# A change to a kernel

A Trainium2 kernel in raw Bass. Each change is traced through the code before it is run; then its result is given, and at the end why.

## The inputs

From the reference program:

~~~python
kernel_name = 'mk_seq_postln_d1_jaxref_r8_d91f28'
~~~

The reference program's inputs, by name, type and shape:

~~~text
L0_attn_x: float32 [8, 512, 256]
L0_attn_w_qkv: float32 [256, 768]
L0_attn_w_out: float32 [256, 256]
L0_ffn_gate_w: float32 [16, 256]
L0_ffn_gate_b: float32 [16]
L0_ffn_w1: float32 [16, 176, 256]
L0_ffn_b1: float32 [16, 176]
L0_ffn_w2: float32 [16, 256, 176]
L0_ffn_b2: float32 [16, 256]
L0_ffn_w3: float32 [16, 176, 256]
L0_ffn_b3: float32 [16, 176]
L0_ffn_ws1: float32 [352, 256]
L0_ffn_bs1: float32 [352]
L0_ffn_ws2: float32 [256, 352]
L0_ffn_bs2: float32 [256]
L0_ffn_ws3: float32 [352, 256]
L0_ffn_bs3: float32 [352]
~~~

## The kernel

This version passes the check below. Parts that the changes do not touch are left out, as marked.

~~~python
from contextlib import ExitStack
import numpy as np
import concourse.bass as bass
from concourse import mybir
P = 128
B, S, D = 8, 512, 256
HEADS, HD = 16, 16
E, H, HS, TOP_K = 16, 176, 352, 6
KD = D // P
QT = S // P
GH = 4
NG = HEADS // GH
# ... lines 13 to 18 left out
T_ALL = B * S
PAY = 276
ID_COL = D + E
CAP = T_ALL + P
UNUSED_ROW = E * CAP
PAD_RUNS = 16
BLOCKS = 207
UNROLL = 8
LAST_BLOCKS = BLOCKS % UNROLL
HK = H // 2
UP, W2_AT = 2 * H, 4 * H
W_COLS = W2_AT + 2 * D
W_E = 2 * W_COLS
BIAS_AT, BIAS_K, DOWN_K = 96, 98, 100
ST = 3
# ... lines 34 to 40 stand in the diff
MASKED = -1e30
TAKEN = -3.0e38
TWO_ONES = float(np.array([0x3F803F80], np.uint32).view(np.float32)[0])
# ... lines 44 to 49 left out
assert SF % ST_BANKS == 0
# ... lines 51 to 59 left out
MISC = {
    (0, 0): "m", (0, 1): "q0", (0, 2): "k0", (0, 3): "v0", (0, 4): "v1", (0, 5): "q1", (0, 6): "k1", (0, 7): "t0",
    (1, 1): "t1", (1, 2): "m", (1, 4): "p0", (1, 5): "p1",
    (2, 1): "m", (2, 4): "x0", (2, 5): "x1",
# ... lines 64 to 96 left out
QK = NEXT_BATCH[:4]
BATCH_BEFORE = ("t0", "t1", "p0", "p1", "x0", "x1", "r", "d")
# ... lines 99 to 107 left out
SCATTERS_LAST.update({(1, s): 1 for s in (0, 2, 3, 4, 5)})
SCATTERS_LAST.update({(2, s): 1 for s in (0, 1, 2, 3, 6, 7)})
SCATTERS_LAST.update({(3, 0): 1, (3, 1): 1, (3, 2): 2, (3, 3): 1, (3, 4): 2})
# ... lines 111 to 126 stand in the diff
LATE_W_AT = {3: ((0, 0),), 4: ((0, 1),), 7: ((1, 0),), 8: ((1, 1),), 11: ((2, 0),), 12: ((2, 1),), 15: ((3, 0), (3, 1))}
LATE_LOAD_AT = {5: 0, 8: 1, 12: 2, 15: 3}
# ... lines 129 to 139 stand in the diff
def fills_of(g, s):
    done = sum(FILLS_OF_SUB[g][:s])
    return tuple(range(done, done + FILLS_OF_SUB[g][s]))
# ... lines 143 to 145 left out
    first, last = isinstance(b, int) and b == 0, isinstance(b, int) and b == B - 1
    if first and stage in BATCH_BEFORE:
        return False
    return not (last and (stage in NEXT_BATCH or (stage == "m" and g == NG - 1)))
# ... lines 150 to 162 left out
assert len(MISC) % 2 == 0
def epilogue_fill(stage):
    return fill_of(FILLS_BEFORE_EPILOGUE + EPILOGUE.index(stage) + 1)
def postln_layer(nc, xT, x, wqk, wv, wo, gw, gb, ws, we, b13, b2s, out):
# ... lines 167 to 172 left out
    def sem(name):
        return ctx.enter_context(nc.semaphore(name))
    def sb(name, shape, dt=fp32, where=ctx):
        return where.enter_context(nc.sbuf_tensor(name, shape, dt))
    def sa(name, shape, dt=fp32):
        return sb(name, shape, dt, phase_a)
    with ctx:
# ... lines 180 to 241 left out
        before = sa("before", [P, P], bf16)
# ... lines 243 to 267 left out
        w_raw = [sb(f"w_raw{n}", [P, W_COLS], where=phase_w) for n in range(2)]
# ... lines 269 to 274 left out
        sb("raw_end", [P, 2 * W_COLS - 4 * KD * P * 2 - 2 * H])
        late_raw = sb("late_raw", [P, W_COLS], where=phase_l)
        phase_l.close()
        hidden = [sb(f"hidden{n}", [P, HT_TOK]) for n in range(2)]
        h_hi = [sb(f"h_hi{n}", [P, HT_TOK], f32r) for n in range(2)]
        h_lo = [sb(f"h_lo{n}", [P, HT_TOK], f32r) for n in range(2)]
        X1T = [sb(f"x1T_{n}", [P, 2, KD, HT_TOK], f32r) for n in range(2)]
        w_shared = sb("ws_hi_lo", [P, ST, 2, 6, P], f32r)
        W = [w_shared[:, :, n] for n in range(2)]
        z_sb = [sb(f"z_sb{n}", [P, HALF, D], where=phase_z) for n in range(2)]
        x1T_raw = [sb(f"x1T_raw{n}", [P, KD, HT_TOK], where=phase_z) for n in range(2)]
        phase_z.close()
        y_sb = [sb(f"y_sb{n}", [P, D]) for n in range(4)]
        xb = [sb(f"xb{n}", [P, PAY]) for n in range(4)]
# ... lines 289 to 300 stand in the diff
        st = [psum[:, n, :] for n in range(ST_BANKS)]
        sm = [psum[:, n, :] for n in (2, 4, 5)]
# ... lines 303 to 307 left out
        y_ps = [psum[:, 4 + n, :] for n in range(2)]
        xt_ps = [psum[:, n, :] for n in (2, 6)]
        ht_ps = [psum[:, n, :] for n in (3, 7)]
# ... lines 311 to 360 left out
        passed_pool = sem("passed_pool")
# ... lines 362 to 374 left out
        late_loaded = [sem(f"late_loaded{n}") for n in range(len(x1T_late))]
# ... lines 376 to 378 left out
        h_hi_done = sem("h_hi_done")
        h_lo_done = sem("h_lo_done")
        down_done = sem("down_done")
        z_done = sem("z_done")
        z_stored = [sem(f"z_stored{n}") for n in range(2)]
# ... lines 384 to 396 left out
        y_full = sem("y_full")
        y_out = sem("y_out")
# ... lines 399 to 411 stand in the diff
        LAST = B - 1
        STEPS_R = 11
# ... lines 414 to 419 stand in the diff
        def raw_x1T(hc):
            if hc == HC1 + 1:
                return X1T[hc % 2][:, 1].bitcast(fp32), x1T_loaded[hc % 2], 16 * (hc // 2 + 1)
            if hc < HC1 + 1:
                return x1T_raw[hc % 2], x1T_loaded[hc % 2], 16 * (hc // 2 + 1)
            return x1T_late[hc - HC1 - 2], late_loaded[hc - HC1 - 2], 16
        def rows_of(flat, hc):
            rows = flat[hc * HT_TOK:hc * HT_TOK + HT_TOK]
            if hc == HC1 + 1:
                return rows.rearrange("(q p) d -> p q d", p=P)
            return rows.rearrange("(p q) d -> p q d", q=HALF)
        def in_order(src, dst, hc):
            if hc == HC1 + 1:
                return src[:], dst
            return (src[:].rearrange("p k (t q) -> p k q t", q=HALF), dst.rearrange("p k (q t) -> p k q t", q=HALF))
        def split_x1_of(T):
            if T // ST + 1 == HC1:
                return HC1 if T % ST == 0 else None
            return T // ST + 1 if T % ST == 1 and T // ST + 1 < HALVES else None
        def tokens_of(rows, t):
            return rows[t * S:t * S + S].rearrange("(q p) d -> p q d", p=P)
        def settle(eng, passed):
            eng.sem_inc(passed, 1)
        def moved(j0, k):
            return j0 + (k // UNROLL) * UNROLL, k % UNROLL
        def by_blocks(eng, body):
            for turn in range(LATE_TURNS):
                body(UNROLL * turn, turn == 0, False)
            with eng.Fori(0, BLOCKS // UNROLL - LATE_TURNS) as turn:
                body(UNROLL * turn + LATE_TURNS * UNROLL, False, False)
            body(BLOCKS - LAST_BLOCKS, False, True)
# ... lines 451 to 459 stand in the diff
            sp.dma_start(xT_raw[:], xT[0]).then_inc(xT_loaded, 16)
            sp.dma_start(wv_raw, wv).then_inc(w_loaded, 16)
# ... lines 462 to 464 left out
            def load_stack(nb, par, half):
                stacks = ((stack_q[par], Q_BLOCKS), (stack_k[par], K_BLOCKS))
                for n, part in ((0, 0), (1, 0), (0, 1), (0, 2), (1, 1), (1, 2)):
# ... lines 468 to 470 left out
                    bank, count = fill_of(tile + 1) if nb == 0 else fill_no(nb - 1, key_of(QK[tile]))
                    ready, value = ((misc_free[bank], count), (part_m_done, 4 * nb + tile + 1),
# ... lines 473 to 530 left out
            def load_x1T(hc):
                buf, loaded, _ = raw_x1T(hc)
                sp.wait_ge(x1_stored, STORED * (hc // 2 + 2))
                sp.dma_start(buf[:], x1T_of(hc)).then_inc(loaded, 16)
# ... lines 535 to 544 left out
            def store_pads():
                sp.wait_ge(pads_set, 16)
                sp.wait_ge(pad_rows_done, 1)
                for e in range(0, E, 4):
# ... lines 549 to 551 left out
                    for n, r in enumerate(rows):
                        tiles, pads = TILES_TO_PADS
                        sp.wait_ge(down_done, PADS_FROM + (e + n) * tiles // pads)
# ... lines 555 to 565 left out
            def load_late_w(m):
                if m == 0:
                    sp.wait_ge(down_done, T1)
# ... lines 569 to 571 left out
            def load_blocks(j0, first, last):
# ... lines 573 to 577 left out
                if first:
# ... lines 579 to 581 left out
                    sp.wait_ge(x1T_lo_done, HC1 + 1)
                for k in range(blocks_of(last)):
                    if not (first and k < 4):
                        sp.wait_ge(xt_full, j0 + (k - 3))
                        sp.wait_ge(xb_used, j0 + (k - 3))
# ... lines 587 to 597 stand in the diff
            sp.dma_start(bias[:], b13).then_inc(small_loaded, 16)
            sp.dma_start(b2_rows[:], b2s).then_inc(small_loaded, 16)
            load_stack(0, 0, 0)
# ... lines 601 to 605 left out
            late = T_ALL + P - HC1 * HT_TOK
            sp.dma_start(z_d[HC1 * HT_TOK:T_ALL + P].rearrange("(q p) d -> p q d", p=P),
                         b2_rows[:].unsqueeze(1).to_broadcast([P, late // P, D])).then_inc(z_set, 16)
            sp.dma_start(x1_d[T_ALL:T_ALL + P], b2_rows[:]).then_inc(z_set, 16)
# ... lines 610 to 612 left out
            sp.dma_start(pads_d, pad_block[:]).then_inc(pads_set, 16)
            for b in range(B):
                iteration(b, b % 2)
# ... lines 616 to 624 stand in the diff
                    load_final(i, src, dst)
# ... lines 626 to 633 stand in the diff
            def fill(no, banks=shared):
                bank, count = no
                pe.wait_ge(misc_free[bank], count - 1)
# ... lines 637 to 644 left out
            def scores_for_max(G, par, g, f):
# ... lines 646 to 651 left out
                for i, h in enumerate(heads):
# ... lines 653 to 809 left out
            def epilogue(t):
# ... lines 811 to 815 left out
                for stage in EPILOGUE_AT.get(t, ()):
                    misc_stage(B, 0, stage, fill(epilogue_fill(stage), shared_late), LAST % 2)
            def shared_up(T):
                t, hc, n = T % ST, T // ST, bank_of(T)
# ... lines 820 to 823 left out
                if T in (T1, T1 + 1):
                    pe.wait_ge(hb_done, BLOCKS - 1 + T - T1)
                elif T >= 2:
                    pe.wait_ge(hidden_done, T - 1)
                src = X1T[hc % 2]
                for i in range(2):
                    last = three_pass(uv_ps[n][:, i * HT_TOK:(i + 1) * HT_TOK], lambda a, k: W[a][:, t, 2 * i + k, :],
                                      lambda b, k: src[:, b, k, :])
                last.then_inc(uv_tile_full, 1)
            def shared_down(T):
                t, hc, n = T % ST, T // ST, bank_of(T)
# ... lines 835 to 846 stand in the diff
            def block_tables():
                pe.wait_ge(table_step, TABLE_STEPS)
# ... lines 849 to 853 left out
            def x_rows(j0, k):
                pe.wait_ge(xb_loaded[k % 4], 4 * j0 + 16 * (k // 4 + 1))
                for d in range(KD):
                    last = nc.tensor.transpose(xt_ps[k % 2][:, d * P:d * P + P], xb[k % 4][:, d * P:d * P + P], ident[:])
                last.then_inc(xt_full, 1)
            def block_up(j0, k, at, first):
# ... lines 860 to 862 left out
                else:
                    pe.wait_ge(hidden_done, T1 - 1 + k)
                pe.wait_ge(x_lo_done, j0 + (k + 1))
                nc.tensor.matmul(uv, select[0:BIAS_K, :], w_flat[0:BIAS_K, bass.ds(at + W_COLS + W2_AT, UP)],
# ... lines 867 to 881 left out
            def block_down(j0, k, at, early):
# ... lines 883 to 885 left out
                else:
                    pe.wait_ge(z_done, HC1 - 1 + k)
# ... lines 888 to 896 left out
                last.then_inc(y_full, 1)
            def blocks(j0, first, last):
# ... lines 899 to 905 left out
                count = blocks_of(last)
# ... lines 907 to 939 left out
            end, k = BLOCKS - LAST_BLOCKS, LAST_BLOCKS - 1
# ... lines 941 to 951 left out
        def _(act):
# ... lines 953 to 964 left out
            def split_w(i):
# ... lines 966 to 976 left out
                else:
# ... lines 978 to 980 left out
                    copy(w_all[:, e, 0, W2_AT:W_COLS], w_raw[i % 2][:, W2_AT:W_COLS], row_mask[:, 0:1]).then_inc(
# ... lines 982 to 988 left out
            def misc_stage(b, g, stage, no, misc=None):
# ... lines 990 to 992 left out
                bank, count = no
                act.wait_ge(misc_full[bank], count)
# ... lines 995 to 1075 left out
            for n, stage in enumerate(PROLOGUE[:-1]):
                misc_stage(-1, 0, stage, fill_of(n + 1), PROLOGUE_BANKS[n])
                if n == K_BY_ACT:
                    bank, count = fill_of(n + 1)
                    act.wait_ge(misc_free[bank], count)
# ... lines 1081 to 1095 left out
            def silu(T):
                n = bank_of(T)
                act.wait_ge(uv_tile_full, T + 1)
                if T >= 2:
                    act.wait_ge(h_lo_done, T - 1)
                nc.scalar.activation(hidden[n][:], uv_ps[n][:, 0:HT_TOK], ACT.Silu,
                                     bias=bias[:, 0, T % ST:T % ST + 1]).then_inc(gated_done, 1)
            def high(T):
                act.wait_ge(hidden_done, T + 1)
                if T >= 2:
                    act.wait_ge(down_done, T - 1)
                copy(h_hi[bank_of(T)][:], hidden[bank_of(T)][:]).then_inc(h_hi_done, 1)
            def high_x(j0, k, early):
# ... lines 1109 to 1111 left out
                copy(xb_hi[k % 2][:], xt_ps[k % 2][:, 0:D].rearrange("p (d t) -> p d t", d=KD)).then_inc(x_hi_done, 1)
            def high_h(j0, k, early):
                act.wait_ge(ht_full, j0 + (k + 1))
                if not (early and k < 2):
                    act.wait_ge(y_full, j0 + (k - 1))
                elif k == 0:
                    act.wait_ge(hb_ones, 2)
                copy(hb_hi[k % 2][0:HK], ht_ps[k % 2][0:HK, 0:D].rearrange("p (d t) -> p d t", d=KD)).then_inc(
# ... lines 1120 to 1125 left out
            def weigh(j0, k, early):
                act.wait_ge(y_full, j0 + (k + 1))
                act.wait_ge(combine_done, j0 + (k + 1))
                if not (early and k < 4):
# ... lines 1130 to 1136 stand in the diff
                e = W_ORDER[W_FRONT - ST + m]
                if half == 0:
# ... lines 1139 to 1149 left out
                else:
                    copy(w_all[:, e, 0, W2_AT:W_COLS], late_raw[:, W2_AT:W_COLS], row_mask[:, 0:1]).then_inc(
                        late_w_hi, 1)
            def blocks(j0, first, last):
                for k in range(blocks_of(last)):
# ... lines 1155 to 1158 left out
                    if not (last and k == LAST_BLOCKS - 1):
                        high_x(*moved(j0, k + 1), first)
                    block_silu(j0, k, first)
                    if first and k < 2:
                        store_z(HC1 - 2 + k)
                    if first and k == 2:
                        load_x1T(HC1 + 1)
                    for m, half in LATE_W_AT.get(j0 + k, ()) if isinstance(j0, int) else ():
                        split_late_w(m, half)
# ... lines 1168 to 1174 stand in the diff
            act.wait_ge(small_loaded, 32)
            def load_x1T(hc):
                buf, loaded, _ = raw_x1T(hc)
                act.wait_ge(x1_stored, STORED * (hc // 2 + 2))
                act.wait_ge(x1T_lo_done, hc - 1)
                if hc == HC1 + 1:
                    act.wait_ge(uv_tile_full, T1)
                act.dma_start(buf[:], x1T_of(hc)).then_inc(loaded, 16)
# ... lines 1183 to 1185 left out
            def store_z(hc):
                act.wait_ge(z_done, hc + 1)
                act.dma_start(rows_of(z_d, hc), z_sb[hc % 2][:]).then_inc(z_stored[hc % 2], 16)
# ... lines 1189 to 1192 left out
            for T in range(T1):
                if T == SOFTMAX_TILE:
                    router_softmax(LAST)
                silu(T)
                if T == 0:
                    load_x1T(2)
# ... lines 1199 to 1217 left out
            end, k = BLOCKS - LAST_BLOCKS, LAST_BLOCKS - 1
# ... lines 1219 to 1239 left out
        def _(dve):
            def split_w(i):
                dve.wait_ge(wt_hi, i + 1)
                if i < ST:
                    nc.vector.tensor_tensor(W[1][:, i],
                                            w_raw[i % 2][:, 0:6 * P].rearrange("p (s n) -> p s n", s=6),
                                            W[0][:, i].bitcast(fp32), ALU.subtract).then_inc(wt_lo, 1)
                else:
                    e = W_ORDER[i - ST]
                    nc.vector.tensor_tensor(w_all[:, e, 1, :], w_raw[i % 2][:], w_all[:, e, 0, :].bitcast(fp32),
                                            ALU.subtract).then_inc(wt_lo, 1)
            def low_x1(hc):
# ... lines 1252 to 1254 left out
                low = in_order(src, X1T[hc % 2][:, 1], hc)[1]
                nc.vector.tensor_tensor(low, raw, high, ALU.subtract).then_inc(x1T_lo_done, 1)
# ... lines 1257 to 1277 left out
            def misc_stage(b, tp, stage, no):
                t = b - 1
                if stage[0] == "p":
                    f = int(stage[1])
                    bank, count = no
                    dve.wait_ge(misc_full[bank], count)
# ... lines 1284 to 1287 left out
                    nc.vector.tensor_tensor(x1p[tp][:, 2 * f:2 * f + 2, 0:D],
                                            banks_of(b)[bank].rearrange("p (q d) -> p q d", q=2),
                                            x_res[:, 2 * f:2 * f + 2, :], ALU.add).then_inc(misc_free[bank], 1)
# ... lines 1291 to 1295 left out
            def rest_of(nb, tile, no):
                dve.wait_ge(misc_free[no[0]], no[1])
                nc.vector.tensor_tensor(rest[:, tile % 2, :], rest[:, tile % 2, :],
                                        parts[tile % 2][0][:, tile // 2, :], ALU.subtract).then_inc(rest_done, 1)
            def low_x_of(nb):
                dve.wait_ge(xT_hi_done, nb + 1)
                nc.vector.tensor_tensor(XT[1][:], xT_raw[:], XT[0][:].bitcast(fp32), ALU.subtract).then_inc(
                    xT_lo_done, 1)
            def split_shift(G, gpar, no, step):
                high, mid, low = shift_parts[gpar]
                if step == 0:
                    dve.wait_ge(misc_free[no[0]], no[1])
                    nc.vector.tensor_tensor(shift_rest[:], shift[:], high[:], ALU.subtract).then_inc(shift_step, 1)
# ... lines 1309 to 1311 left out
                else:
                    dve.wait_ge(shift_step, 3 * G + 2)
                    nc.vector.tensor_tensor(low[:], shift_rest[:], mid[:], ALU.subtract).then_inc(shift_step, 1)
# ... lines 1315 to 1318 left out
            def norm_rows(G, g):
# ... lines 1320 to 1322 left out
                nc.vector.tensor_tensor(dst.rearrange("p q (h d) -> p q h d", h=GH), rows[:, :, :, 0:HD],
                                        recip[:].unsqueeze(3).to_broadcast([P, QT, GH, HD]),
                                        ALU.mult).then_inc(rows_used, 1)
            def route(t, tp, no, part):
                base = STEPS_R * t
                if part == 0:
# ... lines 1329 to 1332 left out
                    nc.vector.tensor_tensor(logits[:], rows[:, :, 0:E], logit_lo[:], ALU.add).then_inc(
                        misc_free[no[0]], 1)
                elif part == 1:
# ... lines 1336 to 1338 left out
                    nc.vector.tensor_tensor(logits[:], logits[:], top[:].unsqueeze(2).to_broadcast([P, QT, E]),
                                            ALU.subtract).then_inc(router_step, 1)
                elif part == 2:
# ... lines 1342 to 1346 left out
                    nc.vector.tensor_tensor(gate[:], expo[:], total[:].unsqueeze(2).to_broadcast([P, QT, E]),
                                            ALU.mult).then_inc(router_step, 1)
                elif part == 3:
                    dve.wait_ge(router_step, base + 6)
                    nc.vector.tensor_tensor(biased[:, :, 0:E], gate[:],
                                            gate_b[:].unsqueeze(1).to_broadcast([P, QT, E]),
                                            ALU.add).then_inc(router_step, 1)
# ... lines 1354 to 1358 left out
                else:
# ... lines 1360 to 1368 left out
                    nc.vector.scalar_tensor_tensor(x1p[tp][:, :, D:ID_COL], marked[:, :, 0:E], TAKEN, gate[:],
                                                   ALU.is_equal, ALU.mult).then_inc(router_step, 1)
                    nc.vector.tensor_scalar(chosen[:], marked[:, :, 0:E], TAKEN, None, ALU.is_equal).then_inc(
                        router_step, 1)
            def rank(t, tp, no):
                bank, count = no
                full = banks_of(t + 1)[bank]
                dve.wait_ge(misc_full[bank], count)
                nc.vector.tensor_tensor(place[:], full[:, 0:QT * E].rearrange("p (q e) -> p q e", q=QT),
                                        carry[:].unsqueeze(1).to_broadcast([P, QT, E]), ALU.add).then_inc(rank_step, 1)
                dve.wait_ge(rank_step, RANKED * t + 1)
                nc.vector.tensor_tensor(carry[:], full[:, QT * E:QT * E + E], carry[:], ALU.add).then_inc(
                    misc_free[bank], 1)
                nc.vector.tensor_tensor(place[:], place[:], chosen[:], ALU.mult).then_inc(rank_step, 1)
# ... lines 1383 to 1388 left out
                nc.vector.tensor_scalar(index[tp][:].rearrange("p (q k) -> p q k", q=QT), top_place[:, :, 0:TOP_K],
                                        1.0, None, ALU.subtract).then_inc(index_done, 1)
            def expert_rows(no):
                dve.wait_ge(misc_free[no[0]], no[1])
                nc.vector.tensor_scalar(pad_rows[:], carry[0:1, :], 1.0, None, ALU.subtract).then_inc(pad_rows_done, 1)
# ... lines 1394 to 1398 left out
                nc.vector.tensor_scalar(skip[:], n_blocks[:], -float(P), float(CAP), ALU.mult, ALU.add).then_inc(
                    table_step, 1)
                settle(dve, passed_dve)
                nc.vector.tensor_tensor_scan(last_block[:], scan_ones[:], n_blocks[:], 0.0, ALU.mult,
                                             ALU.add).then_inc(table_step, 1)
            def block_rows():
# ... lines 1405 to 1410 left out
                nc.vector.tensor_tensor(skipped[:], passed_e[:], skip[:].unsqueeze(1).to_broadcast([P, 2, E]),
                                        ALU.mult).then_inc(table_step, 1)
                dve.wait_ge(table_step, 7)
                nc.vector.reduce_sum(skipped_rows[:], skipped[:], AX.X).then_inc(table_step, 1)
                nc.vector.tensor_scalar(of_block[:, 2:4], expert_of[:], float(W_E), None, ALU.mult).then_inc(table_step, 1)
                dve.wait_ge(table_step, 9)
                nc.vector.scalar_tensor_tensor(of_block[:, 0:2], block_no[:], float(P), skipped_rows[:], ALU.mult,
                                               ALU.add).then_inc(table_step, 1)
# ... lines 1419 to 1508 left out
            for n, ((hi, lo), raw, names) in enumerate(
# ... lines 1510 to 1512 left out
                nc.vector.tensor_tensor(lo[:].rearrange(names), raw, hi[:].bitcast(fp32).rearrange(names),
                                        ALU.subtract).then_inc(w_lo_done, 1)
                if n == 0:
                    dve.wait_ge(xT_hi_done, 1)
                    nc.vector.tensor_tensor(XT[1][:], xT_raw[:], XT[0][:].bitcast(fp32), ALU.subtract).then_inc(
                        xT_lo_done, 1)
            dve.wait_ge(w_hi_done, 4)
            nc.vector.tensor_tensor(GW[:, :, E:2 * E], gw_raw[:], GW[:, :, 0:E].bitcast(fp32),
                                    ALU.subtract).then_inc(w_lo_done, 1)
# ... lines 1522 to 1529 left out
            nc.vector.tensor_tensor(row_mask[:], scan_ones[:, 0:1], ident[:, BIAS_AT + 1:BIAS_AT + 2],
                                    ALU.subtract).then_inc(mask_set, 1)
            dve.wait_ge(mask_set, 2)
            nc.vector.tensor_tensor(row_mask[:], row_mask[:], ident[:, BIAS_AT + 3:BIAS_AT + 4],
                                    ALU.subtract).then_inc(mask_set, 1)
# ... lines 1535 to 1542 left out
            def hide(T):
                n = bank_of(T)
                dve.wait_ge(gated_done, T + 1)
                nc.vector.scalar_tensor_tensor(hidden[n][:], uv_ps[n][:, HT_TOK:2 * HT_TOK],
                                               bias[:, 1, T % ST:T % ST + 1], hidden[n][:], ALU.add,
                                               ALU.mult).then_inc(hidden_done, 1)
            def low(T):
                dve.wait_ge(h_hi_done, T + 1)
                n = bank_of(T)
                nc.vector.tensor_tensor(h_lo[n][:], hidden[n][:], h_hi[n][:].bitcast(fp32),
                                        ALU.subtract).then_inc(h_lo_done, 1)
            def shared_out(hc):
# ... lines 1555 to 1561 stand in the diff
                nc.vector.tensor_tensor(xb_lo[k % 2][:], xt_ps[k % 2][:, 0:D].rearrange("p (d t) -> p d t", d=KD),
                                        xb_hi[k % 2][:].bitcast(fp32), ALU.subtract).then_inc(x_lo_done, 1)
            def low_h(j0, k):
                dve.wait_ge(hb_hi_done, j0 + (k + 1))
                nc.vector.tensor_tensor(hb_lo[k % 2][0:HK], ht_ps[k % 2][0:HK, 0:D].rearrange("p (d t) -> p d t", d=KD),
                                        hb_hi[k % 2][0:HK].bitcast(fp32), ALU.subtract).then_inc(hb_lo_done, 1)
            def weights_of(j0, k):
                nc.vector.scalar_tensor_tensor(pick[:, k % 4, :], expert_no[:], block_e[:, bass.ds(j0 + k, 1)],
                                               xb[k % 4][:, D:ID_COL], ALU.is_equal, ALU.mult,
# ... lines 1571 to 1573 left out
            def block_hide(j0, k):
                dve.wait_ge(silu_done, j0 + (k + 1))
                nc.vector.tensor_tensor(hb[k % 2][:], uv_ps[k % 2][:, H:2 * H], hb[k % 2][:], ALU.mult).then_inc(
                    hb_done, 1)
            def split_late_w(m, half):
                e = W_ORDER[W_FRONT - ST + m]
                cols = slice(W2_AT * half, W_COLS if half else W2_AT)
                dve.wait_ge(late_w_hi, 2 * m + half + 1)
                nc.vector.tensor_tensor(w_all[:, e, 1, cols], late_raw[:, cols], w_all[:, e, 0, cols].bitcast(fp32),
                                        ALU.subtract).then_inc(late_w_lo, 1)
            def blocks(j0, first, last):
                for k in range(blocks_of(last)):
                    if not (first and k < 2):
                        low_h(*moved(j0, k - 2))
                    if not (last and k == LAST_BLOCKS - 1):
                        low_x(*moved(j0, k + 1), first)
                        weights_of(*moved(j0, k + 1))
                    block_hide(j0, k)
                    if first and k == 0:
# ... lines 1593 to 1625 stand in the diff
                nc.vector.tensor_tensor(t_lo[:, k, :], t_raw[:, k, :], t_hi[:, k, :].bitcast(fp32),
                                        ALU.subtract).then_inc(t_lo_done, 1)
            for T in range(T1):
                for stage in EPILOGUE_AT.get(T - 1, ()):
                    if stage[0] in "tx":
                        low_t(stage)
                if T == T1 - 1:
                    shared_out(HC1 - 2)
                hide(T)
                if T >= 1:
                    low(T - 1)
# ... lines 1637 to 1640 left out
                if T >= 5 and (T - 5) % ST == 0 and T < T1 - 1:
# ... lines 1642 to 1645 left out
            low(T1 - 1)
            by_blocks(dve, blocks)
            end, k = BLOCKS - LAST_BLOCKS, LAST_BLOCKS - 1
            low_h(end, k - 1)
            hide(T1)
            low_h(end, k)
            hide(T1 + 1)
            low(T1)
            low_x1(HC1 + 1)
# ... lines 1655 to 1671 stand in the diff
                pool.wait_ge(exp_done, SF * G + (4, 8, 10, 12)[kt])
                settle(pool, passed_pool)
# ... lines 1674 to 1676 left out
            def split_x(nb):
                pool.wait_ge(xT_hi_done, nb + 1)
                nc.gpsimd.tensor_tensor(XT[1][:], xT_raw[:], XT[0][:].bitcast(fp32), ALU.subtract).then_inc(
                    xT_lo_done, 1)
            def misc_stage(b, g, stage, no):
                t = b - 1
                if stage[0] in "tx":
                    k = int(stage[1])
                    pool.wait_ge(misc_free[no[0]], no[1])
                    nc.gpsimd.tensor_tensor(t_lo[:, k, :], t_raw[:, k, :], t_hi[:, k, :].bitcast(fp32),
                                            ALU.subtract).then_inc(t_lo_done, 1)
            def last_part(nb, tile):
                part, half = parts[tile % 2], tile // 2
                pool.wait_ge(part_m_done, 4 * nb + (tile + 1))
                nc.gpsimd.tensor_tensor(part[2][:, half, :], rest[:, tile % 2, :], part[1][:, half, :],
                                        ALU.subtract).then_inc(part_l_done, 1)
            def inverse_std(ready, step, c):
                tiles = slice(0, QT)
                pool.wait_ge(ready, 4 * c + 4)
                settle(pool, passed_pool)
                nc.gpsimd.tensor_scalar(var_eps[:, tiles], mean_var[:, tiles, 1], EPS, None, ALU.add).then_inc(
# ... lines 1698 to 1747 left out
            nc.gpsimd.iota(pad_block[:, ID_COL:ID_COL + 1].bitcast(i32), pattern=[[1, 1]], base=T_ALL,
# ... lines 1749 to 1754 left out
            nc.gpsimd.iota(step[:], pattern=[[CAP, E], [P, T_ALL // P]], base=1, channel_multiplier=0,
# ... lines 1756 to 1760 left out
            for tile in range(4):
                last_part(0, tile)
# ... lines 1763 to 1773 stand in the diff
                    pool.wait_ge(scattered[n], 16 * SCATTERS * (B // 2))
                for n in range(2):
# ... lines 1776 to 1782 left out
            def add_rows(j0, k, early):
                pool.wait_ge(y_out, j0 + (k + 1))
                if not (early and k < 2):
# ... lines 1786 to 1792 stand in the diff
                settle(pool, passed_pool)
                nc.gpsimd.indirect_dma_start(
                    out=(x1_d, z_d)[k % 2][:, :], out_offset=bass.IndirectOffsetOnAxis(ap=tokens[:, k:k + 1], axis=0),
                    in_=y_sb[k % 4][:], in_offset=None, compute_op=ALU.add).then_inc(added[k % 2], 16)
# ... lines 1797 to 1799 left out
            def final_sum(m):
                i = FINAL_ORDER[m]
                pool.wait_ge(fin_loaded[i], 32)
                nc.gpsimd.tensor_tensor(fin_x[i][:], fin_x[i][:], fin_z[i][:], ALU.add).then_inc(fin_sum, 1)
# ... lines 1804 to 1807 left out
            for n in range(SCATTERS):
                tiles, scatters = TILES_TO_SCATTERS
                pool.wait_ge(down_done, PACED_FROM + n * tiles // scatters)
                scatter(LAST, LAST % 2, n)
            bias_rows()
            by_blocks(pool, blocks)
# ... lines 1814 to 1835 stand in the diff
    x = f["L0_attn_x"]
    wqkv = f["L0_attn_w_qkv"].reshape(KD, P, 3, 2, HEADS // 2, HD)
# ... lines 1838 to 1842 left out
    for n, (w, bias) in enumerate((("L0_ffn_ws1", "L0_ffn_bs1"), ("L0_ffn_ws3", "L0_ffn_bs3"))):
# ... lines 1844 to 1850 left out
    we = np.zeros((E, P, W_COLS), np.float32)
    for n, name in enumerate(("L0_ffn_w1", "L0_ffn_w3")):
# ... lines 1853 to 1888 left out
~~~

## The check

Each version is built for the chip and then run in the instruction-level simulator with its race detector on. The run must end, and the outputs must be finite and agree with the reference within bounds. A version can fail by a data race, a semaphore race, a deadlock, NaN or inf, wrong values, a read of memory that it has not written, or a refusal by the build. The simulator fills memory that was never written with NaN and refuses most reads of bytes that still belong to an earlier tile.

## Change 1, to the kernel above

~~~diff
--- before.py
+++ after.py
@@ -34,7 +34,7 @@
 HALF = 2
 HT_TOK = HALF * P
 HALVES = T_ALL // HT_TOK
-HC1 = 10
+HC1 = 9
 T1 = ST * HC1
 T_SH = ST * HALVES
 EPS = 1e-5
@@ -111,16 +111,16 @@
 RANK_AT = (0, 0)
 ROWS_TILE = 1
 FIRST_W_AT = {(0, 4): 0, (1, 0): 1, (1, 4): 2, (2, 0): 3, (2, 6): 4, (3, 2): 5}
-EPILOGUE_AT = {2: ("t0", "t1"), 4: ("p0", "p1"), 6: ("x0", "x1"), 8: ("r",), 10: ("d",)}
-NORMALIZE_TILE, SOFTMAX_TILE, STORE_X1_TILE, RANK_TILE = 5, 9, 8, 10
+EPILOGUE_AT = {2: ("t0", "t1"), 4: ("p0", "p1"), 7: ("x0", "x1"), 9: ("r",), 12: ("d",)}
+NORMALIZE_TILE, SOFTMAX_TILE, STORE_X1_TILE, RANK_TILE = 5, 10, 9, 12
 SCATTERS_UP_TO_INVERSE = 9
-TABLE_TILES = (11, 12, 14)
+TABLE_TILES = (13, 14, 16)
 W_ITEMS = ST + E
 W_ORDER = (0, 1, 14, 2, 3, 4, 5, 6, 7, 8, 9, 10, 11, 12, 13, 15)
 W_ITEM_AT = {2: 6, 4: 7, 6: 8, 9: 9, 12: 10, 15: 11, 18: 12, 21: 13, 24: 14}
 W_LOAD_AT = {15: 12, 18: 13, 21: 14}
-PACED_FROM, TILES_TO_SCATTERS = 9, (2, 3)
-PADS_FROM, TILES_TO_PADS = 13, (3, 4)
+PACED_FROM, TILES_TO_SCATTERS = 10, (1, 2)
+PADS_FROM, TILES_TO_PADS = 14, (1, 2)
 W_FRONT, W_ON_SP = max(W_ITEM_AT.values()) + 1, min(W_LOAD_AT.values())
 LATE_W = W_ITEMS - W_FRONT
 LATE_TURNS = 2
@@ -129,11 +129,13 @@
 LATE_CHECK = 4
 assert all((e - (E - TOP_K)) * T_ALL >= P * UNROLL * (LATE_TURNS + 1) for e in W_ORDER[W_FRONT - ST:])
 AFTER_SCORES, AFTER_ATTEND, AFTER_ROUTER, AFTER_RANK, AFTER_TABLES, AFTER_SCATTER = 2, 5, 9, 12, 13, 15
-FINAL_ORDER = (10, 0, 1, 11, 2, 3, 12, 4, 5, 13, 6, 7, 14, 8, 9, 15)
 FINAL_FIRST = 2
 FINAL_GROUPS = ((0, 4), (4, 8), (8, 12), (12, 14), (14, 16))
 NORMALIZED_BEHIND = 6
-FINAL_FROM = DVE_LOW_UP_TO = T1 + 6
+FINAL_FROM, SUMS_AHEAD = T1 + 8, 3
+NORMALIZED_BY_ACT = T_ALL // HT_TOK - 4
+FINAL_ORDER = (HC1,) + tuple(i for i in range(T_ALL // HT_TOK) if i != HC1)
+assert 2 * T_ALL <= P * (BLOCKS - LAST_BLOCKS - 4) and KD * HT_TOK * (T_ALL // HT_TOK - HC1 - 2) <= 2 * 2 * W_COLS
 SPLIT_FIRST_X1_AT = (3, 4)
 CLEARED, CONSTS = 10, 14
 GAP, GAP2 = 352, 3160
@@ -289,12 +291,13 @@
         w_all = sb("we_hi_lo", [P, E, 2, W_COLS], f32r, phase_b)
         w_flat = w_all[:].rearrange("p e n c -> p (e n c)")
         phase_b.close()
+        x1T_late = [sb(f"x1T_late{n}", [P, KD, HT_TOK]) for n in range(HALVES - HC1 - 2)]
         fin_x = [sb(f"fin_x{n}", [P, HALF, D]) for n in range(HALVES)]
         fin_z = [sb(f"fin_z{n}", [P, HALF, D]) for n in range(HALVES)]
-        x1T_late = [sb(f"x1T_late{n}", [P, KD, HT_TOK]) for n in range(HALVES - HC1 - 2)]
         fin_stats = sb("fin_stats", [P, HALVES, HALF, 6])
         fin_mv = sb("fin_mv", [P, HALVES, HALF, 2])
         fin_var = sb("fin_var", [P, HALVES, HALF])
+        fin_less = sb("fin_less", [P, HALVES, HALF])
         fin_rstd = sb("fin_rstd", [P, HALVES, HALF])
         fin_shift = sb("fin_shift", [P, HALVES, HALF])
         psum = ctx.enter_context(nc.psum_tensor("psum", [P, 8, S], fp32))
@@ -399,13 +402,13 @@
         added = [sem(f"added{n}") for n in range(2)]
         fin_loaded = [sem(f"fin_loaded{n}") for n in range(HALVES)]
         fin_sum = sem("fin_sum")
-        fin_y = sem("fin_y")
         fin_stats_done = sem("fin_stats_done")
         fin_mv_done = sem("fin_mv_done")
         fin_var_done = sem("fin_var_done")
         fin_rstd_done = sem("fin_rstd_done")
         fin_shift_done = sem("fin_shift_done")
         fin_done = sem("fin_done")
+        fin_half_done = sem("fin_half_done")
         out_stored = sem("out_stored")
         block = ctx.enter_context(nc.Block())
         PARTS3 = ((0, 0), (0, 1), (1, 0))
@@ -414,6 +417,7 @@
         STORED = 32
         SCATTERS = QT * TOP_K
         TABLE_STEPS = 11
+        SUM_BANKS = 6
         RANKED = 3
         def x1T_of(hc):
             return x1T_d[hc // 2, :, :, hc % 2 * HT_TOK:hc % 2 * HT_TOK + HT_TOK]
@@ -451,9 +455,11 @@
         def blocks_of(last):
             return LAST_BLOCKS if last else UNROLL
         def bank_of(T):
-            return (T + (T >= T1)) % 2
+            return (T + T1 + (T >= T1)) % 2
         def sum_of(hc):
-            return (hc + (hc >= HC1)) % 2
+            if hc < HC1:
+                return y_ps[(hc + HC1) % 2]
+            return (y_ps[::-1] + xt_ps + ht_ps)[(hc - HC1) % SUM_BANKS]
         @block.sync
         def _(sp):
             sp.dma_start(wqk_raw, wqk).then_inc(wqk_loaded, 16)
@@ -587,11 +593,15 @@
                     sp.dma_start(xb[k % 4][:], xs_d[bass.ds(rows[k], P), :]).then_inc(xb_loaded[k % 4], 16)
                     if isinstance(j0, int) and j0 + k in LATE_LOAD_AT:
                         load_late_w(LATE_LOAD_AT[j0 + k])
+                    if last and k < len(x1T_late):
+                        load_x1T(HC1 + 2 + k)
             def load_final(i, src, dst):
                 sp.dma_start(dst[i][:], rows_of(src, i)).then_inc(fin_loaded[i], 16)
-            def store_final(k):
-                i = FINAL_ORDER[k]
-                sp.wait_ge(fin_done, k + 1)
+            def store_final(m):
+                i = FINAL_ORDER[m]
+                sp.wait_ge(fin_done, m + 1)
+                if m >= NORMALIZED_BY_ACT:
+                    sp.wait_ge(fin_half_done, m - NORMALIZED_BY_ACT + 1)
                 sp.dma_start(rows_of(out, i), fin_x[i][:]).then_inc(out_stored, 16)
             table = tables[:].rearrange("o q j -> o (q j)")
             sp.sem_inc(x1_stored, STORED)
@@ -616,9 +626,6 @@
             shared_tiles()
             sp.wait_ge(tables_loaded, 64)
             by_blocks(sp, load_blocks)
-            sp.wait_ge(y_full, BLOCKS)
-            for hc in range(HC1 + 2, HALVES):
-                load_x1T(hc)
             for n, src, dst in ((1, z_d, fin_z), (0, x1_d, fin_x)):
                 sp.wait_ge(added[n], 16 * ((BLOCKS + 1 - n) // 2))
                 for i in FINAL_ORDER[:FINAL_FIRST]:
@@ -626,8 +633,8 @@
             for i in FINAL_ORDER[FINAL_FIRST:]:
                 load_final(i, x1_d, fin_x)
                 load_final(i, z_d, fin_z)
-            for k in range(HALVES):
-                store_final(k)
+            for m in range(HALVES):
+                store_final(m)
             sp.wait_ge(out_stored, 16 * HALVES)
         @block.tensor
         def _(pe):
@@ -835,12 +842,14 @@
                 pe.wait_ge(h_lo_done, T + 1)
                 if t == 0 and hc in (HC1, HC1 + 1):
                     pe.wait_ge(y_out, BLOCKS - 1 + hc - HC1)
-                elif t == 0 and hc >= 2:
+                elif t == 0 and 2 <= hc < HC1:
                     pe.wait_ge(z_done, hc - 1)
+                elif t == 0 and hc >= HC1 + SUM_BANKS:
+                    pe.wait_ge(z_done, hc - SUM_BANKS + 1)
                 for j in range(HALF):
                     for m, (a, b) in enumerate(PARTS3):
                         last = nc.tensor.matmul(
-                            y_ps[sum_of(hc)][:, j * D:j * D + D], (h_hi, h_lo)[a][n][:, j * P:j * P + P],
+                            sum_of(hc)[:, j * D:j * D + D], (h_hi, h_lo)[a][n][:, j * P:j * P + P],
                             W[b][:, t, 4:6, :].rearrange("p d n -> p (d n)"),
                             start=t == 0 and j == 0 and m == 0, stop=t == ST - 1 and m == 2, skip_group_check=True)
                 last.then_inc(down_done, 1)
@@ -1130,7 +1139,7 @@
                     act.wait_ge(added[k % 2], 8 * j0 + 16 * (k // 2 - 1))
                 elif k == 0:
                     for n in range(2):
-                        act.wait_ge(z_stored[n], 16 * (HC1 // 2))
+                        act.wait_ge(z_stored[n], 16 * ((HC1 + 1 - n) // 2))
                 nc.scalar.activation(y_sb[k % 4][:], y_ps[k % 2][:, 0:D], ACT.Copy,
                                      scale=combine[:, k:k + 1]).then_inc(y_out, 1)
             def split_late_w(m, half):
@@ -1168,7 +1177,7 @@
             def normalized(m):
                 i = FINAL_ORDER[m]
                 act.wait_ge(fin_shift_done, [first <= m for first, _ in FINAL_GROUPS].count(True))
-                for q in range(HALF):
+                for q in range(HALF if m < NORMALIZED_BY_ACT else 1):
                     last = nc.scalar.activation(fin_x[i][:, q, :], fin_x[i][:, q, :], ACT.Identity,
                                                 bias=fin_shift[:, m, q:q + 1], scale=fin_rstd[:, m, q:q + 1])
                 last.then_inc(fin_done, 1)
@@ -1555,7 +1564,7 @@
                 dve.wait_ge(down_done, ST * (hc + 1))
                 if hc >= 2:
                     dve.wait_ge(z_stored[hc % 2], 16 * (hc // 2))
-                nc.vector.tensor_tensor(z_sb[hc % 2][:], y_ps[hc % 2].rearrange("p (q d) -> p q d", q=HALF),
+                nc.vector.tensor_tensor(z_sb[hc % 2][:], sum_of(hc).rearrange("p (q d) -> p q d", q=HALF),
                                         b2_rows[:].unsqueeze(1).to_broadcast([P, HALF, D]), ALU.add).then_inc(z_done, 1)
             def low_x(j0, k, early):
                 dve.wait_ge(x_hi_done, j0 + (k + 1))
@@ -1593,33 +1602,32 @@
                         shared_out(HC1 - 1)
                     for m, half in LATE_W_AT.get(j0 + k, ()) if isinstance(j0, int) else ():
                         split_late_w(m, half)
+            def final_add(m):
+                i = FINAL_ORDER[m]
+                dve.wait_ge(down_done, ST * (i + 1))
+                dve.wait_ge(fin_sum, m + 1)
+                nc.vector.tensor_tensor(fin_x[i][:], sum_of(i).rearrange("p (q d) -> p q d", q=HALF), fin_x[i][:],
+                                        ALU.add).then_inc(z_done, 1)
             def final_stats(m):
                 i = FINAL_ORDER[m]
-                dve.wait_ge(fin_sum, m + 1)
                 if i >= HC1:
-                    dve.wait_ge(down_done, ST * (i + 1))
-                    nc.vector.tensor_tensor(fin_x[i][:], y_ps[sum_of(i)].rearrange("p (q d) -> p q d", q=HALF), fin_x[i][:],
-                                            ALU.add).then_inc(z_done, 1)
                     dve.wait_ge(z_done, i + 1)
+                else:
+                    dve.wait_ge(fin_sum, m + 1)
                 for q in range(HALF):
                     last = nc.vector.bn_stats(fin_stats[:, m, q, :], fin_x[i][:, q, :])
                 last.then_inc(fin_stats_done, 1)
+            def final_aggregate(m):
                 dve.wait_ge(fin_stats_done, m + 1)
                 settle(dve, passed_dve)
                 for q in range(HALF):
                     last = nc.vector.bn_aggr(fin_mv[:, m, q, :], fin_stats[:, m, q, :])
                 last.then_inc(fin_mv_done, 1)
-                for first, end in FINAL_GROUPS:
-                    if m == end - 1:
-                        units = slice(first, end)
-                        dve.wait_ge(fin_mv_done, m + 1)
-                        nc.vector.tensor_scalar(fin_var[:, units, :], fin_mv[:, units, :, 1], EPS, None,
-                                                ALU.add).then_inc(fin_var_done, 1)
-            def final_shift(k):
-                units = slice(*FINAL_GROUPS[k])
-                dve.wait_ge(fin_rstd_done, k + 1)
-                nc.vector.scalar_tensor_tensor(fin_shift[:, units, :], fin_mv[:, units, :, 0], -1.0,
-                                               fin_rstd[:, units, :], ALU.mult, ALU.mult).then_inc(fin_shift_done, 1)
+            def normalized_half(m):
+                i = FINAL_ORDER[m]
+                dve.wait_ge(fin_shift_done, [first <= m for first, _ in FINAL_GROUPS].count(True))
+                nc.vector.tensor_scalar(fin_x[i][:, 1, :], fin_x[i][:, 1, :], fin_rstd[:, m, 1:2], fin_shift[:, m, 1:2],
+                                        ALU.mult, ALU.add).then_inc(fin_half_done, 1)
             def low_t(stage):
                 no, k = epilogue_fill(stage), int(stage[1])
                 dve.wait_ge(misc_free[no[0]], no[1])
@@ -1655,17 +1663,20 @@
             for T in range(T1 + 2, FINAL_FROM + HALVES):
                 if T < T_SH:
                     hide(T)
-                if T - 1 < DVE_LOW_UP_TO:
+                if T - 1 < T_SH:
                     low(T - 1)
                 if T < T_SH and split_x1_of(T) is not None:
                     low_x1(split_x1_of(T))
                 m = T - FINAL_FROM
-                for k, (_, end) in enumerate(FINAL_GROUPS):
-                    if m == end + 1:
-                        final_shift(k)
+                if m >= 0 and FINAL_ORDER[m] >= HC1:
+                    final_add(m)
+                if m >= 1:
+                    final_aggregate(m - 1)
                 if m >= 0:
                     final_stats(m)
-            final_shift(len(FINAL_GROUPS) - 1)
+            final_aggregate(HALVES - 1)
+            for m in range(NORMALIZED_BY_ACT, HALVES):
+                normalized_half(m)
         @block.gpsimd
         def _(pool):
             def mask(G, kt):
@@ -1763,11 +1774,6 @@
             split_x(1)
             for b in range(B):
                 iteration(b, b % 2)
-            def low(T):
-                pool.wait_ge(h_hi_done, T + 1)
-                n = bank_of(T)
-                nc.gpsimd.tensor_tensor(h_lo[n][:], hidden[n][:], h_hi[n][:].bitcast(fp32),
-                                        ALU.subtract).then_inc(h_lo_done, 1)
             def bias_rows():
                 pool.wait_ge(wt_lo, W_FRONT)
                 for n in range(2):
@@ -1786,7 +1792,7 @@
                     pool.wait_ge(added[k % 2], 8 * j0 + 16 * (k // 2))
                 elif k == 0:
                     for n in range(2):
-                        pool.wait_ge(z_stored[n], 16 * (HC1 // 2))
+                        pool.wait_ge(z_stored[n], 16 * ((HC1 + 1 - n) // 2))
                     pool.wait_ge(z_set, 32)
                 else:
                     pool.wait_ge(x1_stored, STORED * (B + 1))
@@ -1814,22 +1820,27 @@
             def final_inverse(k):
                 first, end = FINAL_GROUPS[k]
                 units = slice(first, end)
-                pool.wait_ge(fin_var_done, k + 1)
+                pool.wait_ge(fin_mv_done, end)
+                settle(pool, passed_pool)
+                nc.gpsimd.tensor_scalar(fin_var[:, units, :], fin_mv[:, units, :, 1], EPS, None,
+                                        ALU.add).then_inc(fin_var_done, 1)
+                nc.gpsimd.tensor_scalar(fin_less[:, units, :], fin_mv[:, units, :, 0], -1.0, None,
+                                        ALU.mult).then_inc(fin_var_done, 1)
+                pool.wait_ge(fin_var_done, 2 * k + 2)
                 nc.gpsimd.tensor_tensor(fin_rstd[:, units, :], fin_var[:, units, :],
                                         half_neg[:, 0:HALF * (end - first)].rearrange("p (m q) -> p m q", q=HALF),
                                         ALU.pow).then_inc(fin_rstd_done, 1)
-            for T in range(DVE_LOW_UP_TO, FINAL_FROM + HALVES):
-                m = T - FINAL_FROM
-                if T < T_SH:
-                    low(T)
-                if m == 0:
-                    final_sum(0)
-                    final_sum(1)
+                pool.wait_ge(fin_rstd_done, k + 1)
+                nc.gpsimd.tensor_tensor(fin_shift[:, units, :], fin_less[:, units, :], fin_rstd[:, units, :],
+                                        ALU.mult).then_inc(fin_shift_done, 1)
+            for m in range(SUMS_AHEAD):
+                final_sum(m)
+            for m in range(HALVES):
                 for k, (_, end) in enumerate(FINAL_GROUPS):
                     if m == end:
                         final_inverse(k)
-                if m + 2 < HALVES:
-                    final_sum(m + 2)
+                if m + SUMS_AHEAD < HALVES:
+                    final_sum(m + SUMS_AHEAD)
             final_inverse(len(FINAL_GROUPS) - 1)
 def laid_out(i):
     f = {k: np.asarray(v) for k, v in i.items()}
~~~

### Trace

1. Inventory of the hunks, in order.
 - Constants: HC1 10→9, so T1 = 27; epilogue, softmax, rank and table tiles; pacing of scatters and pads; FINAL_FROM = 35; FINAL_ORDER = (9, 0..8, 10..15); two asserts.
 - SBUF: five `x1T_late` now at the start of the freed `w_all`; new `fin_less`.
 - Semaphores: `fin_y` out, `fin_half_done` in.
 - `bank_of`, `sum_of` with six PSUM banks.
 - SP: late x1T loads inside the last turn, the wait on `y_full` gone, `store_final`.
 - PE: `shared_down` waits and target.
 - ACT and Pool: `z_stored` counts; `normalized` does half for m ≥ 12.
 - DVE: `final_add`, `final_aggregate`, `normalized_half`, all of `low`; `final_shift` gone.
 - Pool: `low` gone; variance, negation and shift in `final_inverse`.

2. Does odd HC1 break the hand-over of the uv banks? `bank_of(T)` = (T+27+(T>=27))%2: T=25→0, 26→1, 27→1, 28→0. `block_up` k=0 on uv_ps[0] waits `hidden_done` 26 (T up to 25, bank 0). Back again, T=27 waits `hb_done` 206, which is block 205 (k=5, bank 1), and T=28 waits 207. The counts fit.

3. y banks. hc=7→y_ps[0], hc=8→y_ps[1]. `block_down` waits `z_done` 8 for k=0 and 9 for k=1: right. hc=9→y_ps[1] waits `y_out` 206 (k=5), hc=10→y_ps[0] waits 207. Then hc=11..14 take banks 2, 6, 3, 7 and hc=15 takes bank 5 again.

4. Are banks 2, 6, 3, 7 free at hc=11..14, where no wait is added? xt_ps readers are `high_x` and `low_x`; `pe.wait_ge(x_lo_done, j0 + (k + 1))` stands in `block_up`, so PE has seen 207 for block 206. The ht_ps readers feed `y_full`: the wait in `block_down` is unprinted, but a down product that reads `hb_lo` needs `hb_lo_done`. The wait for `y_out` 207 at hc=10 adds ACT's side. Bank 5 at hc=15 waits `z_done` 10: nine `shared_out` plus `final_add` of hc 9, the first in FINAL_ORDER. Later additions come in ascending hc, so `z_done >= i+1` identifies the right one. `start` on the first matmul clears the bank's bits, and the second column half then overwrites, as the Trainium skill's PSUM page describes.

5. z stores. n=0: (10)//2 = 5 stores (0,2,4,6,8); n=1: 9//2 = 4 (1,3,5,7). The old HC1//2 = 4 would have missed hc 8; the new form counts it. The `z_d` preset starts at row 2304 and 1920/128 = 15 is whole.

6. x1T for hc=10: `X1T[0][:, 1]`, `x1T_loaded[0]` at 96. Loads 0,2,4,6,8 make 80, and this one 96. Last reader of X1T[0] is tile 26; `act.wait_ge(uv_tile_full, T1)` = 27 covers it. `split_x1_of(24)` = 9, and hc=10 is explicit. The (q p) order of rows follows HC1+1 in `rows_of` and `in_order` alike.

7. Do late loads overwrite weights in use? Five buffers of 512 floats cover floats 0..2559; an expert takes 2*1216 = 2432, so experts 0 and 1. At last turn k=0, j0=200, SP has waited `xt_full` 197, so PE, whose matmuls complete in order, is past block 195 or so. Two experts hold at most 8192 rows, 64 blocks, and the cumulative scan orders experts upward. The assert 8192 <= 128*196 closes it. Writers of those weights lie before PE's reads. `late_loaded` has one semaphore per buffer; k < 5 fits in 7 blocks.

8. The removed `sp.wait_ge(y_full, BLOCKS)`: what did it guard? The first fin_z loads now follow only `added[1]` >= 16*103, through block 205, so block 206 may still be reading weights. fin_z[9] lies at float 2560+8192+4608 = 15360, inside expert 6; fin_z[0] at 10752, inside expert 4. Block 206 belongs to the last expert (from float 36480) under ascending order. No bytes meet. Every fin_x load and the remaining fin_z loads follow `added[0]` >= 16*104, which is behind `y_out` 207. In bytes, the final tiles take 2560+16384 floats plus small ones, below 38912.

9. DVE's final loop, T=29..50. `low` runs 28..47 after explicit 27; `hide` 29..47. h_lo reuse: `high(T)` waits `down_done` T-1 before `h_hi_done`. m=0 at T=35: `down_done` 30 and `fin_sum` 1, both reachable. m=15 at T=50: `down_done` 48 after `low(47)` at T=48. No cycle with PE at hc=15, since `final_add(0)` precedes T=45.

10. Pool against DVE. Sums 0..2 come first, then m+3. At m=4, `final_inverse(0)` waits `fin_mv_done` 4, produced at DVE m=4 with `fin_sum` up to 5 needed; 7 sums are issued. At m=12: DVE needs 13 sums, 15 issued. At m=14: DVE needs 15, 16 issued. The last waits 16 from `final_aggregate(15)`. `fin_var_done` rises by two per group, waited as 2k+2; then `fin_rstd_done`, then one `fin_shift_done`. All operands are SBUF, legal on GpSimd.

11. Halves. m=12..15: ACT writes q=0, DVE q=1, after the group's `fin_shift_done`. SP waits `fin_done` m+1 and `fin_half_done` m-11. Statistics were read before the shift existed, so no rewrite races. `final_add` has one PSUM input.

12. Could pacing deadlock? Scatter n=23 waits 10+11 = 21, pads end at 14+7 = 21, both under 27 and no later than the old 24. Epilogue offsets r→softmax, x→store, d→rank keep their distance of 1, 2, 0; tables follow at 13, 14, 16. The unprinted stage loops cannot be checked further. ACT's unprinted placement of `normalized`, if behind by 6, starts at T=41, while its mv 4 arrives at T=39.

13. Weighing: nothing printed fails. The riskiest access is the x1T_late load over live weights, closed by `xt_full` 197 together with the assert on 2*T_ALL; the fin_z load without `y_full` comes next, closed by its byte offsets. What remains is unprinted epilogue code. The forecast is a pass.

Verdict before the run: it passes the check (chance of passing: 81 in 100).

### Result

The version passed the check. It also gave the right result on a Trainium2 chip.

## Why change 1 passed

A near version failed with a data race:

~~~text
PsumBankConflict: PSUM bank conflict (core 0): DVE READ(psum) and the earlier PE WRITE(psum) both use PSUM bank 4, partitions 0-31, and nothing orders them: the earlier instruction is PE instruction #3192 and engine DVE is only synchronized with PE instructions through #3186.
Prior Instruction I-5554 :  PE Matmult out=[dt.float32@psum_set+2304:[[4096, 128], [1, 256]]] in=[dt.float32r@ws_hi_lo_set+512:[[4608, 128], [1, 256]], dt.float32r@h_lo0_set+128:[[256, 128], [1, 128]]] start_tensor_calc=False stop_tensor_calc=False tile_size=(128, 128) tile_position=(0, 0)  update:S[down_done]++1
[cut]
~~~

From that version to this one:

~~~diff
--- before.py
+++ after.py
@@ -1565,5 +1565,5 @@
                 if hc >= 2:
                     dve.wait_ge(z_stored[hc % 2], 16 * (hc // 2))
-                nc.vector.tensor_tensor(z_sb[hc % 2][:], y_ps[hc % 2].rearrange("p (q d) -> p q d", q=HALF),
+                nc.vector.tensor_tensor(z_sb[hc % 2][:], sum_of(hc).rearrange("p (q d) -> p q d", q=HALF),
                                         b2_rows[:].unsqueeze(1).to_broadcast([P, HALF, D]), ALU.add).then_inc(z_done, 1)
             def low_x(j0, k, early):
~~~

With HC1 = 9, `sum_of` returns `y_ps[(hc + HC1) % 2]` for hc below 9. PE therefore sums hc=0 in `y_ps[1]` (bank 5) and hc=1 in `y_ps[0]` (bank 4). `shared_out` reads `sum_of(hc)` after `dve.wait_ge(down_done, ST * (hc + 1))`, so the counted tiles are the ones that wrote the bank it reads.

The near version kept `y_ps[hc % 2]` in `shared_out`. For hc=0 that is bank 4, guarded by `down_done` 3 alone. The message names a PE write at psum+2304, the second half of bank 4. It uses h_lo0 and the ws slice at offset 512 (t=0, high part), and increments `down_done`. That fits the last matmul of T=3, since hc=1 writes `y_ps[0]` and `bank_of(3)` is 0. The pair is likely this write and the `shared_out(0)` read; the printed part of the message does not name the DVE instruction.

In the earlier kernel HC1 = 10 and `(hc + (hc >= HC1)) % 2` equals `hc % 2` below HC1, so the same read was right there.

The deciding rule is that no two engines may use one PSUM bank and quadrant unordered. It stands in the message and in the Trainium skill's PSUM page, where such a collision is a hardware error.

The trace in hindsight. The forecast was right, but the bank that decides the near version was only half checked. Step 3 works out the PE side ("hc=7→y_ps[0], hc=8→y_ps[1]") and never sets `shared_out`'s read against it; step 1 omits that hunk.

Step 10 is false in "`fin_sum` up to 5 needed": `final_aggregate(3)` runs before `final_stats(4)`, and no `final_add` falls at m=4, so 4 suffice. The conclusion stands with 7 issued. Step 1 also miscounts in "two asserts": the diff adds one `assert`, with two conditions joined by `and`.

Steps 7 and 8 rest on left-out table code for the ascending expert order. Step 4 rests on an unprinted `block_down` wait, step 12 on unprinted stage loops and a guessed place for `normalized`. The pass settles these for the tested inputs.

To carry over. When a change makes the writer's PSUM bank depend on a new parity, evaluate writer and reader bank formulas for the first indices and check that the reader's semaphore counts that same bank's writes.
